# A change to a kernel

A Trainium2 kernel in Tile for eight cores. Each change is traced through the code before it is run; then its result is given, and at the end why.

## The inputs

From the reference program:

~~~python
kernel_name = 'mk_seq_postln_d1_jaxref_r4_f91004'
_drawn_inputs = setup_float32
def setup_float32(seed: int=0):
    np.random.seed(seed)
    _w = jnp.asarray
    def _L0_attn_setup():
        import jax, jax.numpy as jnp
        import numpy as np
        B_SZ, L, D, N, R = (2, 512, 512, 128, 128)
        key = jax.random.key(0)
        ks = jax.random.split(key, 8)
        s = lambda k, shape: jax.random.normal(k, shape, jnp.float32) * 0.02
        return {'x': jax.random.normal(ks[0], (B_SZ, L, D), jnp.float32), 'norm_w': jnp.ones((D,), jnp.float32), 'select_proj_w': s(ks[1], (D, D)), 'select_proj_b': jnp.zeros((D,), jnp.float32), 'select_gate': jnp.ones((D,), jnp.float32), 'x_proj_w': s(ks[2], (R + 2 * N, D)), 'dt_proj_w': s(ks[3], (D, R)), 'dt_proj_b': jnp.zeros((D,), jnp.float32), 'A_log': s(ks[4], (D, N)), 'D_param': jnp.ones((D,), jnp.float32), 'out_proj_w': s(ks[5], (D, D))}
    _L0_attn_in = _L0_attn_setup()
    def _L0_ffn_setup():
        import jax, jax.numpy as jnp
        import numpy as np
        DIM_IN = 512
        DIM_HIDDEN = 2048
        key = jax.random.key(0)
        k_x, k_g, k_u, k_d = jax.random.split(key, 4)
        s_in = 1.0 / np.sqrt(DIM_IN)
        s_hid = 1.0 / np.sqrt(DIM_HIDDEN)
        x = jax.random.normal(k_x, (4, 512, DIM_IN), dtype=jnp.float32)
        w_gate = jax.random.uniform(k_g, (DIM_HIDDEN, DIM_IN), jnp.float32, -s_in, s_in)
        w_up = jax.random.uniform(k_u, (DIM_HIDDEN, DIM_IN), jnp.float32, -s_in, s_in)
        w_down = jax.random.uniform(k_d, (DIM_IN, DIM_HIDDEN), jnp.float32, -s_hid, s_hid)
        return {'x': x, 'w_gate': w_gate, 'w_up': w_up, 'w_down': w_down}
    _L0_ffn_in = _L0_ffn_setup()
    _d = {'L0_attn_x': _L0_attn_in['x'], 'L0_attn_norm_w': _L0_attn_in['norm_w'], 'L0_attn_select_proj_w': _L0_attn_in['select_proj_w'], 'L0_attn_select_proj_b': _L0_attn_in['select_proj_b'], 'L0_attn_select_gate': _L0_attn_in['select_gate'], 'L0_attn_x_proj_w': _L0_attn_in['x_proj_w'], 'L0_attn_dt_proj_w': _L0_attn_in['dt_proj_w'], 'L0_attn_dt_proj_b': _L0_attn_in['dt_proj_b'], 'L0_attn_A_log': _L0_attn_in['A_log'], 'L0_attn_D_param': _L0_attn_in['D_param'], 'L0_attn_out_proj_w': _L0_attn_in['out_proj_w'], 'L0_ffn_w_gate': _L0_ffn_in['w_gate'], 'L0_ffn_w_up': _L0_ffn_in['w_up'], 'L0_ffn_w_down': _L0_ffn_in['w_down']}
    _x0 = _d['L0_attn_x']
    _d['L0_attn_x'] = jax.random.normal(jax.random.fold_in(jax.random.key(0), 1), (2, 1024, 512), dtype=_x0.dtype)
    del _x0
    return _d
def setup_float32(seed=0):
    import zlib
    import numpy as np
    out = dict(_drawn_inputs(seed))
    spreads = {'L0_attn_norm_w': (1.0, 0.2),
     'L0_attn_select_proj_b': (0.0, 0.8),
     'L0_attn_select_gate': (1.0, 0.6),
     'L0_attn_dt_proj_b': (0.0, 0.8),
     'L0_attn_D_param': (1.0, 0.2)}
    factors = {'L0_attn_dt_proj_w': 8.0, 'L0_attn_A_log': 38.692}
    for name, (base, spread) in spreads.items():
        noise = np.random.default_rng([zlib.crc32(name.encode()), seed]).standard_normal(out[name].shape)
        drawn = base * np.exp(spread * noise) if base else spread * noise
        out[name] = jnp.asarray(drawn.astype(out[name].dtype))
    for name, factor in factors.items():
        out[name] = (out[name] * factor).astype(out[name].dtype)
    return out
def setup_inputs():
    return {k: jnp.asarray(v).astype(jnp.bfloat16) for k, v in setup_float32(0).items()}
~~~

## The kernel

This version passes the check below.

~~~python
import concourse.bass as bass
from concourse import mybir
from concourse.kernels.custom_comms.mesh import tile_mesh_allgather_device, tile_mesh_alltoall_device
AF = mybir.ActivationFunctionType
ALU = mybir.AluOpType
F32 = mybir.dt.float32
BF = mybir.dt.bfloat16
PSUM = bass.MemoryType.PSUM
DRAM = bass.MemoryType.DRAM
L = 1024
NCH = 16
GROUP = [list(range(8))]
def input_shard_spec():
    q = ("core_b", "hbm")
    return {
        "L0_attn_dt_proj_w": (q, None),
        "L0_attn_dt_proj_b": (q,),
        "L0_attn_A_log": (q, None),
        "L0_attn_D_param": (q,),
    }
def kernel(tc, ins, outs):
    nc = tc.nc
    out = outs[0]
    M, A = ALU.mult, ALU.add
    x = ins["L0_attn_x"]
    pid = nc.partition_id()
    b = pid // 4
    q = pid % 4
    sg = dict(skip_group_check=True)
    from contextlib import ExitStack
    with ExitStack() as es:
        E = es.enter_context
        P1 = E(tc.tile_pool(name="persist", bufs=1))
        chp = E(tc.tile_pool(name="chain", bufs=4, space=PSUM))
        exp_ = E(tc.tile_pool(name="ex", bufs=2, space=PSUM))
        yp = E(tc.tile_pool(name="yp", bufs=1, space=PSUM))
        mp = E(tc.tile_pool(name="misc", bufs=1, space=PSUM))
        dp = E(tc.tile_pool(name="dscr", bufs=1, space=DRAM))
        def ch_tile(dt=F32):
            return chp.tile([128, 512], F32, name="ch", tag="ch") if dt == F32 else chp.tile([128, 1024], BF, name="chb", tag="ch")
        ident = P1.tile([128, 128], BF, name="ident")
        ones = P1.tile([128, 128], BF, name="ones")
        AM = P1.tile([128, 32, 128], BF, name="AM")
        dtb = P1.tile([128, L], BF, name="dtb")
        dt2 = P1.tile([128, 4, 2, 32], BF, name="dt2")
        Cb = P1.tile([128, L], BF, name="Cb")
        ybase = P1.tile([128, L], F32, name="ybase")
        wgT = P1.tile([128, 4, 2048], BF, name="wgT")
        wuT = P1.tile([128, 4, 2048], BF, name="wuT")
        wdT = P1.tile([128, 16, 512], BF, name="wdT")
        woT = P1.tile([128, 4, 512], BF, name="woT")
        xtok = P1.tile([64, 4, 512], BF, name="xtok")
        eps6 = P1.tile([128, 1], F32, name="eps6")
        mhalf = P1.tile([64, 1], F32, name="mhalf")
        uD = dp.tile([L, 128], BF, name="uD")
        bD = dp.tile([L, 128], BF, name="bD")
        nc.gpsimd.memset(ident[:], 0.0)
        nc.gpsimd.affine_select(out=ident[:], in_=ident[:], compare_op=ALU.not_equal, fill=1.0, base=0, pattern=[[-1, 128]], channel_multiplier=1)
        nc.vector.memset(ones[:], 1.0)
        nc.vector.memset(eps6[:], 1e-6)
        nc.vector.memset(mhalf[:], -0.5)
        with tc.tile_pool(name="pre", bufs=1) as pre:
            xT = pre.tile([128, 4, L], BF, name="xT")
            wsT = pre.tile([128, 4, 512], BF, name="wsT")
            wxT = pre.tile([128, 4, 384], BF, name="wxT")
            wdtT = pre.tile([128, 128], BF, name="wdtT")
            for k in range(4):
                nc.sync.dma_start_transpose(out=xT[:, k, :], in_=x[bass.ds(b, 1), :, k * 128:(k + 1) * 128].rearrange("o t d -> (o t) d"))
            for k in range(4):
                nc.sync.dma_start_transpose(out=wsT[:, k, :], in_=ins["L0_attn_select_proj_w"][:, k * 128:(k + 1) * 128])
            for k in range(4):
                nc.sync.dma_start_transpose(out=wxT[:, k, :], in_=ins["L0_attn_x_proj_w"][:, k * 128:(k + 1) * 128])
            nc.sync.dma_start_transpose(out=wdtT[:], in_=ins["L0_attn_dt_proj_w"][:, :])
            nw = pre.tile([128, 4], BF, name="nw")
            sb = pre.tile([128, 4], BF, name="sb")
            sgt = pre.tile([128, 4], BF, name="sgt")
            nwo = pre.tile([128, 1], BF, name="nwo")
            dpb = pre.tile([128, 1], BF, name="dpb")
            Dp = pre.tile([128, 1], BF, name="Dp")
            al = pre.tile([128, 128], BF, name="al")
            with nc.allow_non_contiguous_dma(reason="small vectors"):
                nc.scalar.dma_start(out=nw[:], in_=ins["L0_attn_norm_w"].rearrange("(k p) -> p k", p=128))
                nc.scalar.dma_start(out=sb[:], in_=ins["L0_attn_select_proj_b"].rearrange("(k p) -> p k", p=128))
                nc.scalar.dma_start(out=sgt[:], in_=ins["L0_attn_select_gate"].rearrange("(k p) -> p k", p=128))
                nc.scalar.dma_start(out=nwo[:], in_=ins["L0_attn_norm_w"][bass.ds(q * 128, 128)].rearrange("(p o) -> p o", o=1))
                nc.scalar.dma_start(out=dpb[:], in_=ins["L0_attn_dt_proj_b"].rearrange("(p o) -> p o", o=1))
                nc.scalar.dma_start(out=Dp[:], in_=ins["L0_attn_D_param"].rearrange("(p o) -> p o", o=1))
            nc.scalar.dma_start(out=al[:], in_=ins["L0_attn_A_log"][:, :])
            nc.scalar.preload_act_table_set("natural_log_exp_and_others")
            sq = pre.tile([128, 4, L], BF, name="sq")
            for k in range(4):
                nc.vector.tensor_tensor(sq[:, k, :], xT[:, k, :], xT[:, k, :], M)
            lnv = pre.tile([128, L], F32, name="lnv")
            rstd = pre.tile([128, L], BF, name="rstd")
            for h in range(2):
                hs = slice(h * 512, h * 512 + 512)
                ps = ch_tile()
                for k in range(4):
                    nc.tensor.matmul(ps[:], ones[:], sq[:, k, hs], start=(k == 0), stop=(k == 3))
                nc.scalar.activation(lnv[:, hs], ps[:], AF.Ln, bias=eps6[:], scale=1.0 / 512)
                nc.scalar.activation(rstd[:, hs], lnv[:, hs], AF.Exp, scale=-0.5)
            an = pre.tile([128, 128], F32, name="an")
            nc.scalar.activation(an[:], al[:], AF.Exp)
            mask = pre.tile([128, 32], F32, name="mask")
            nc.vector.tensor_reduce(mask[:], ident[:].rearrange("p (k r) -> p r k", k=4), axis=mybir.AxisListType.X, op=A)
            nc.vector.tensor_scalar(mask[:], mask[:], -1.0, None, M)
            for r in range(32):
                nc.vector.tensor_scalar(AM[:, r, :], an[:], mask[:, r:r + 1], None, M)
            xnr = pre.tile([128, 4, L], BF, name="xnr")
            for k in range(4):
                nc.vector.tensor_tensor(xnr[:, k, :], xT[:, k, :], rstd[:], M)
            nwf = pre.tile([128, 4], F32, name="nwf")
            nwh = pre.tile([128, 4], F32, name="nwh")
            nc.vector.tensor_copy(nwf[:], nw[:])
            nc.vector.tensor_scalar(nwh[:], nw[:], 0.5, None, M)
            for k in range(4):
                nc.vector.tensor_scalar(wsT[:, k, :], wsT[:, k, :], nwf[:, k:k + 1], None, M)
                nc.vector.tensor_scalar(wxT[:, k, :], wxT[:, k, :], nwh[:, k:k + 1], None, M)
            gh = pre.tile([128, 4], F32, name="gh")
            gb = pre.tile([128, 4], F32, name="gb")
            nc.vector.tensor_scalar(gh[:], sgt[:], 0.5, None, M)
            nc.vector.tensor_tensor(gb[:], gh[:], sb[:], M)
            th = pre.tile([128, 4, L], BF, name="th")
            xm = pre.tile([128, 4, L], BF, name="xm")
            for h in range(2):
                hs = slice(h * 512, h * 512 + 512)
                for m in range(4):
                    ps = ch_tile()
                    for k in range(4):
                        nc.tensor.matmul(ps[:], wsT[:, k, m * 128:(m + 1) * 128], xnr[:, k, hs], start=(k == 0), stop=(k == 3))
                    nc.scalar.activation(th[:, m, hs], ps[:], AF.Tanh, bias=gb[:, m:m + 1], scale=gh[:, m:m + 1])
                    nc.vector.scalar_tensor_tensor(xm[:, m, hs], th[:, m, hs], 1.0, xnr[:, m, hs], A, M)
            dr = pre.tile([128, L], BF, name="dr")
            Bb = pre.tile([128, L], BF, name="Bb")
            dtf = pre.tile([128, L], F32, name="dtf")
            dpbf = pre.tile([128, 1], F32, name="dpbf")
            nc.vector.tensor_copy(dpbf[:], dpb[:])
            for h in range(2):
                hs = slice(h * 512, h * 512 + 512)
                for j, dst in enumerate((dr, Bb, Cb)):
                    ps = ch_tile()
                    for k in range(4):
                        nc.tensor.matmul(ps[:], wxT[:, k, j * 128:(j + 1) * 128], xm[:, k, hs], start=(k == 0), stop=(k == 3))
                    if j == 0:
                        nc.vector.tensor_copy(dst[:, hs], ps[:])
                    else:
                        nc.scalar.activation(dst[:, hs], ps[:], AF.Copy)
                ps = ch_tile()
                nc.tensor.matmul(ps[:], wdtT[:], dr[:, hs], start=True, stop=True)
                nc.scalar.activation(dtf[:, hs], ps[:], AF.Softplus, bias=dpbf[:])
            nc.vector.tensor_copy(dtb[:], dtf[:])
            with nc.allow_low_precision(reason="bf16 exponents"):
                nc.vector.tensor_reduce(dt2[:, :, 0, :].rearrange("p c j -> p (c j)") if False else dt2[:, :, 0, :], dtf[:].rearrange("p (c j i) -> p c j i", c=4, i=8), axis=mybir.AxisListType.X, op=A)
            nc.vector.tensor_copy(dt2[:, :, 1, :], dtf[:].rearrange("p (c j i) -> p c j i", c=4, i=8)[:, :, :, 0])
            hnwo = pre.tile([128, 1], F32, name="hnwo")
            nc.vector.tensor_scalar(hnwo[:], nwo[:], 0.5, None, M)
            Df = pre.tile([128, 1], F32, name="Df")
            nc.vector.tensor_copy(Df[:], Dp[:])
            u = pre.tile([128, L], BF, name="u")
            nc.vector.scalar_tensor_tensor(u[:], xm[:, bass.ds(q, 1), :].rearrange("p o t -> p (o t)"), hnwo[:], dtf[:], M, M)
            for src, dstD in ((u, uD), (Bb, bD)):
                tp = ch_tile(BF)
                for k in range(8):
                    nc.tensor.transpose(tp[:, k * 128:(k + 1) * 128], src[:, k * 128:(k + 1) * 128], ident[:])
                tsb = pre.tile([128, 8, 128], BF, name="tsb", bufs=2)
                nc.vector.tensor_copy(tsb[:].rearrange("p a d -> p (a d)"), tp[:])
                nc.sync.dma_start(out=dstD[:, :].rearrange("(a p) d -> p a d", p=128), in_=tsb[:])
            cbp = pre.tile([128, L], BF, name="cbp")
            nc.vector.tensor_tensor(cbp[:], Cb[:], Bb[:], M)
            cbu = pre.tile([128, L], F32, name="cbu")
            for h in range(2):
                hs = slice(h * 512, h * 512 + 512)
                ps = ch_tile()
                nc.tensor.matmul(ps[:], ones[:], cbp[:, hs], start=True, stop=True)
                nc.vector.tensor_tensor(cbu[:, hs], ps[:], u[:, hs], M)
            nc.vector.scalar_tensor_tensor(ybase[:], xT[:, bass.ds(q, 1), :].rearrange("p o t -> p (o t)"), Df[:], cbu[:], M, A)
        for k in range(4):
            nc.sync.dma_start_transpose(out=woT[:, k, :], in_=ins["L0_attn_out_proj_w"][:, k * 128:(k + 1) * 128])
        for k in range(4):
            nc.sync.dma_start_transpose(out=wgT[:, k, :], in_=ins["L0_ffn_w_gate"][:, k * 128:(k + 1) * 128])
            nc.sync.dma_start_transpose(out=wuT[:, k, :], in_=ins["L0_ffn_w_up"][:, k * 128:(k + 1) * 128])
        for k in range(16):
            nc.sync.dma_start_transpose(out=wdT[:, k, :], in_=ins["L0_ffn_w_down"][:, k * 128:(k + 1) * 128])
        for bb in range(2):
            nc.sync.dma_start(out=xtok[32 * bb:32 * bb + 32, :, :], in_=x[bb].rearrange("(c r t) d -> r t c d", r=8, t=32)[bass.ds(pid, 1)].rearrange("o t c d -> (o t) c d"))
        ap_ = E(tc.tile_pool(name="ap", bufs=3))
        pap = E(tc.tile_pool(name="pap", bufs=2))
        winp = E(tc.tile_pool(name="win", bufs=2))
        wp = E(tc.tile_pool(name="wp", bufs=8))
        vmp = E(tc.tile_pool(name="vmp", bufs=2))
        mmp = E(tc.tile_pool(name="mmp", bufs=4))
        ysp = E(tc.tile_pool(name="ysp", bufs=2))
        fp = E(tc.tile_pool(name="fp", bufs=1))
        ybank = yp.tile([128, 512], F32, name="ybank")
        zer = P1.tile([128, 128], BF, name="zer")
        nc.vector.memset(zer[:], 0.0)
        nc.tensor.matmul(ybank[:], zer[:], dtb[:, 0:512], start=True, stop=True, **sg)
        a_t, pa_t, uw_t, bw_t, bank, ysb_t = {}, {}, {}, {}, {}, {}
        def e_pa(cc):
            pa = pap.tile([128, 32, 2, 128], BF, name="pa", tag="pa")
            pa_t[cc] = pa
            pv = pa[:].rearrange("p j s d -> p d s j")
            for rg in range(4):
                for qd in range(4):
                    ex = exp_.tile([128, 8, 2, 32], F32, name="ex", tag="ex")
                    for r8 in range(8):
                        r = rg * 8 + r8
                        nc.tensor.matmul(ex[:, r8, :, :], AM[32 * qd:32 * qd + 32, r, :], dt2[32 * qd:32 * qd + 32, cc, :, :], start=True, stop=True, **sg)
                    d0 = 32 * qd + 8 * rg
                    nc.scalar.activation(pv[:, d0:d0 + 8], ex[:], AF.Exp)
                    yield
        def e_a(c):
            at = ap_.tile([128, 7, 8, 128], BF, name="a", tag="a")
            a_t[c] = at
            av = at[:].rearrange("p i j d -> p d j i")
            dv = dtb[:, c * 64:(c + 1) * 64].rearrange("p (j i) -> p j i", i=8)
            for rg in range(4):
                for qd in range(4):
                    ex = exp_.tile([128, 8, 8, 8], F32, name="exa", tag="ex")
                    exv = ex[:].rearrange("p a b c -> p (a b c)")[:, 0:448].rearrange("p (d j i) -> p d j i", d=8, j=8)
                    for r8 in range(8):
                        r = rg * 8 + r8
                        nc.tensor.matmul(exv[:, r8], AM[32 * qd:32 * qd + 32, r, :], dv[32 * qd:32 * qd + 32, :, 1:8], start=True, stop=True, **sg)
                    d0 = 32 * qd + 8 * rg
                    nc.scalar.activation(av[:, d0:d0 + 8], exv, AF.Exp)
                    yield
        def load_win(c):
            uw = winp.tile([128, 16, 128], BF, name="uw", tag="uw")
            bw = winp.tile([128, 16, 128], BF, name="bw", tag="bw")
            for t, D in ((uw, uD), (bw, bD)):
                sv = D[c * 64:(c + 1) * 64, :].rearrange("(u j i e) d -> u e j i d", u=2, j=4, i=4)
                for un in range(2):
                    for e in range(2):
                        p0 = 64 * un + 32 * e
                        nc.sync.dma_start(out=t[p0:p0 + 1, :, :].rearrange("p (j i) d -> p j i d", j=4), in_=sv[un, e].unsqueeze(0))
            uw_t[c], bw_t[c] = uw, bw
        def bu(c, un, i, last):
            bk = ch_tile()
            bank[(c, un)] = bk
            p0 = 64 * un + 32 * (i % 2)
            for jj in range(4):
                s = jj * 4 + i // 2
                nc.tensor.matmul(bk[:, jj * 128:(jj + 1) * 128], bw_t[c][p0:p0 + 1, s, :], uw_t[c][p0:p0 + 1, s, :], start=(jj == 0), stop=True, **sg)
            return bk
        def ymm(c, j, i, src):
            t = c * 64 + j * 8 + i
            col = (c % 8) * 64 + j * 8 + i
            nc.tensor.matmul(ybank[:, col:col + 1], src, Cb[:, t:t + 1], start=False, stop=True, **sg)
        def chain(c):
            load_win(c)
            cur = [bu(c, 0, 0, False), bu(c, 1, 0, False)]
            yield
            for i in range(1, 8):
                for un in range(2):
                    w = wp.tile([128, 4, 128], BF, name="w", tag="w")
                    nc.vector.tensor_tensor(w[:], cur[un][:].rearrange("p (j d) -> p j d", j=4), a_t[c][:, i - 1, 4 * un:4 * un + 4, :], M)
                    nb = bu(c, un, i, i == 7)
                    nc.tensor.matmul(nb[:], ident[:], w[:].rearrange("p j d -> p (j d)"), start=False, stop=True, **sg)
                    cur[un] = nb
                    for jj in range(4):
                        ymm(c, 4 * un + jj, i, w[:, jj, :])
                    yield
        def hphase(c):
            cc = c // 4
            vm = vmp.tile([128, 2, 8, 128], BF, name="vm", tag="vm")
            for j in range(8):
                un, jj = j // 4, j % 4
                jg = (c % 4) * 8 + j
                if c == 0 and j == 0:
                    nc.vector.memset(vm[:, :, 0, :], 0.0)
                else:
                    pc, pj = (c, j - 1) if j > 0 else (c - 1, 7)
                    pb = hist[(pc, pj // 4)]
                    hv = pb[:, (pj % 4) * 128:(pj % 4) * 128 + 128].unsqueeze(1).broadcast_to([128, 2, 128])
                    nc.vector.tensor_tensor(vm[:, :, j, :], hv, pa_t[cc][:, jg, :, :], M)
                    bk = hist[(c, un)]
                    nc.tensor.matmul(bk[:, jj * 128:(jj + 1) * 128], ident[:], vm[:, 0, j, :], start=False, stop=True, **sg)
                    ymm(c, j, 7, vm[:, 0, j, :])
                    ymm(c, j, 0, vm[:, 1, j, :])
                yield
            prev = vm[:, 1, :, :]
            for i in range(1, 7):
                mt = mmp.tile([128, 8, 128], BF, name="m", tag="m")
                eng = nc.vector if (i == 6 and c % 2 == 1) else nc.gpsimd
                eng.tensor_tensor(mt[:], a_t[c][:, i - 1, :, :], prev, M)
                for j in range(8):
                    if not (c == 0 and j == 0):
                        ymm(c, j, i, mt[:, j, :])
                prev = mt[:]
                yield
            if c % 4 == 0:
                ysb_t[cc] = ysp.tile([128, 256], BF, name="ysb", tag="ysb")
            col = (c % 8) * 64
            nc.vector.tensor_tensor(ysb_t[cc][:, (c % 4) * 64:(c % 4) * 64 + 64], ybank[:, col:col + 64], ybase[:, c * 64:(c + 1) * 64], A)
            if c < 8:
                nc.vector.memset(ybank[:, col:col + 64], 0.0)
            yield
        def layernorm(dst, src):
            st = fp.tile([64, 6], F32, name="st", tag="st", bufs=2)
            mv = fp.tile([64, 2], F32, name="mv", tag="mv", bufs=2)
            rs = fp.tile([64, 1], F32, name="rs", tag="rs", bufs=2)
            nc.vector.bn_stats(st[:], src)
            nc.vector.bn_aggr(mv[:], st[:])
            nc.vector.tensor_scalar(rs[:], mv[:, 1:2], 1e-5, None, A)
            nc.gpsimd.tensor_tensor(rs[:], rs[:], mhalf[:], ALU.pow)
            nc.vector.tensor_scalar(dst, src, mv[:, 0:1], rs[:], ALU.subtract, M)
        def post(cc):
            rc = ysp.tile([128, 8, 32], BF, name="rc", tag="rc")
            tile_mesh_alltoall_device(tc, rc[:], ysb_t[cc][:].rearrange("p (s t) -> p s t", s=8), replica_groups=GROUP)
            yield
            rc2 = fp.tile([128, 4, 2, 32], BF, name="rc2", tag="rc2", bufs=2)
            nc.vector.tensor_copy(rc2[:], rc[:].rearrange("p (b k) t -> p k b t", b=2))
            po = mp.tile([64, 512], F32, name="po", tag="mi")
            for k in range(4):
                lt = rc2[:, k].rearrange("p b t -> p (b t)")
                nc.tensor.matmul(po[:], lt, woT[:, k, :], start=(k == 0), stop=(k == 3))
            r = fp.tile([64, 512], F32, name="r", tag="r", bufs=1)
            nc.vector.tensor_tensor(r[:], po[:], xtok[:, cc, :], A)
            yield
            h1 = fp.tile([64, 512], BF, name="h1", tag="h1", bufs=1)
            layernorm(h1[:], r[:])
            yield
            tp = mp.tile([128, 4, 256], BF, name="tp", tag="mi")
            for k in range(4):
                nc.tensor.transpose(tp[:, k, 0:64], h1[:, k * 128:(k + 1) * 128], ident[0:64, 0:64])
            hT = fp.tile([128, 4, 64], BF, name="hT", tag="hT", bufs=2)
            nc.vector.tensor_copy(hT[:], tp[:, :, 0:64])
            yield
            gT = fp.tile([128, 16, 64], BF, name="gT", tag="gT", bufs=1)
            for pc in range(4):
                gu = mp.tile([128, 2, 4, 64], F32, name="gu", tag="mi")
                for w, wt in enumerate((wgT, wuT)):
                    for ht in range(4):
                        hh = pc * 4 + ht
                        for k in range(4):
                            nc.tensor.matmul(gu[:, w, ht, :], wt[:, k, hh * 128:(hh + 1) * 128], hT[:, k, :], start=(k == 0), stop=(k == 3), **sg)
                        yield
                t1 = fp.tile([128, 4, 64], F32, name="t1", tag="t1", bufs=1)
                t2 = fp.tile([128, 4, 64], F32, name="t2", tag="t2", bufs=1)
                nc.scalar.activation(t1[:], gu[:, 0], AF.Tanh, scale=0.5)
                nc.vector.scalar_tensor_tensor(t2[:], t1[:], 1.0, gu[:, 0], A, M)
                nc.vector.scalar_tensor_tensor(gT[:, pc * 4:pc * 4 + 4, :], t2[:], 0.5, gu[:, 1], M, M)
                yield
            pd = mp.tile([64, 512], F32, name="pd", tag="mi")
            for hh in range(16):
                nc.tensor.matmul(pd[:], gT[:, hh, :], wdT[:, hh, :], start=(hh == 0), stop=(hh == 15))
                yield
            r2 = fp.tile([64, 512], F32, name="r2", tag="r", bufs=1)
            nc.vector.tensor_tensor(r2[:], pd[:], h1[:], A)
            ot = fp.tile([64, 512], BF, name="ot", tag="ot", bufs=1)
            layernorm(ot[:], r2[:])
            yield
            ev = fp.tile([64, 8, 512], BF, name="ev", tag="ev", bufs=1)
            tile_mesh_allgather_device(tc, ev[:], ot[:], "R p f -> S p R f", replica_groups=GROUP)
            for bb in range(2):
                nc.sync.dma_start(out=out[bb, cc * 256:(cc + 1) * 256, :].rearrange("(r t) d -> t r d", r=8), in_=ev[32 * bb:32 * bb + 32, :, :])
            yield
        hist = bank
        def run(*gens):
            gens = [g for g in gens]
            while gens:
                for g in list(gens):
                    try:
                        next(g)
                    except StopIteration:
                        gens.remove(g)
        posts = []
        def post_slices(n):
            for _ in range(n):
                while posts:
                    try:
                        next(posts[0])
                        break
                    except StopIteration:
                        posts.pop(0)
                yield
        run(e_pa(0))
        run(e_a(0))
        run(e_a(1))
        for c in range(NCH + 1):
            gens = []
            if c < NCH:
                gens.append(chain(c))
            if c > 0:
                gens.append(hphase(c - 1))
            if c % 4 == 2 and c // 4 + 1 < 4:
                gens.append(e_pa(c // 4 + 1))
            if c + 2 < NCH:
                gens.append(e_a(c + 2))
            gens.append(post_slices(20))
            run(*gens)
            if c > 0 and (c - 1) % 4 == 3:
                posts.append(post((c - 1) // 4))
        while posts:
            run(posts.pop(0))
~~~

## The check

Each version is built for the chip and then run in the instruction-level simulator with its race detector on. The run must end, and the outputs must be finite and agree with the reference within bounds. A version can fail by a data race, a semaphore race, a deadlock, NaN or inf, wrong values, a read of memory that it has not written, or a refusal by the build. The simulator fills memory that was never written with NaN and refuses most reads of bytes that still belong to an earlier tile. Tile gives a tile its slot at its first write; tiles of one tag take their slots in the order in which the code first writes them, while other ready work may be reordered; a deadlock over slots is found when the kernel is built. The race detector takes semaphore waits and drains, with what follows from them, as order. Queue order serves between TensorE's matmuls and transposes, except in the row-tile case below; on another engine it does not order a compute instruction's write after an earlier compute instruction's read, whatever the distance. It also counts as data races, when nothing orders them, two engines on one PSUM bank and 32-partition quadrant, reads included; two matmuls from different row tiles of one tiling mode into one bank and quadrant; and two Pool instructions in which different Q7 cores both read or both write the same 16 partitions, the cores being counted from each operand's start partition. A wait on an engine's compute instruction covers its earlier compute instructions. Most reads of SBUF or PSUM bytes last written under another tensor's name are refused, padding included.

## Change 1, to the kernel above

~~~diff
--- before.py
+++ after.py
@@ -32,9 +32,8 @@
         E = es.enter_context
         P1 = E(tc.tile_pool(name="persist", bufs=1))
         chp = E(tc.tile_pool(name="chain", bufs=4, space=PSUM))
-        exp_ = E(tc.tile_pool(name="ex", bufs=2, space=PSUM))
+        exp_ = E(tc.tile_pool(name="ex", bufs=3, space=PSUM))
         yp = E(tc.tile_pool(name="yp", bufs=1, space=PSUM))
-        mp = E(tc.tile_pool(name="misc", bufs=1, space=PSUM))
         dp = E(tc.tile_pool(name="dscr", bufs=1, space=DRAM))
         def ch_tile(dt=F32):
             return chp.tile([128, 512], F32, name="ch", tag="ch") if dt == F32 else chp.tile([128, 1024], BF, name="chb", tag="ch")
@@ -44,16 +43,16 @@
         dtb = P1.tile([128, L], BF, name="dtb")
         dt2 = P1.tile([128, 4, 2, 32], BF, name="dt2")
         Cb = P1.tile([128, L], BF, name="Cb")
-        ybase = P1.tile([128, L], F32, name="ybase")
+        ybase = P1.tile([128, L], BF, name="ybase")
         wgT = P1.tile([128, 4, 2048], BF, name="wgT")
         wuT = P1.tile([128, 4, 2048], BF, name="wuT")
         wdT = P1.tile([128, 16, 512], BF, name="wdT")
         woT = P1.tile([128, 4, 512], BF, name="woT")
-        xtok = P1.tile([64, 4, 512], BF, name="xtok")
         eps6 = P1.tile([128, 1], F32, name="eps6")
         mhalf = P1.tile([64, 1], F32, name="mhalf")
-        uD = dp.tile([L, 128], BF, name="uD")
-        bD = dp.tile([L, 128], BF, name="bD")
+        uD = [dp.tile([128, 32, 128], BF, name=f"uD{i}") for i in range(3)]
+        BT = P1.tile([128, 8, 128], BF, name="BT")
+        uT = P1.tile([128, 8, 128], BF, name="uT")
         nc.gpsimd.memset(ident[:], 0.0)
         nc.gpsimd.affine_select(out=ident[:], in_=ident[:], compare_op=ALU.not_equal, fill=1.0, base=0, pattern=[[-1, 128]], channel_multiplier=1)
         nc.vector.memset(ones[:], 1.0)
@@ -86,6 +85,10 @@
                 nc.scalar.dma_start(out=dpb[:], in_=ins["L0_attn_dt_proj_b"].rearrange("(p o) -> p o", o=1))
                 nc.scalar.dma_start(out=Dp[:], in_=ins["L0_attn_D_param"].rearrange("(p o) -> p o", o=1))
             nc.scalar.dma_start(out=al[:], in_=ins["L0_attn_A_log"][:, :])
+            zt = pre.tile([128, 4096], BF, name="zt")
+            nc.gpsimd.memset(zt[:], 0.0)
+            for i in range(3):
+                nc.gpsimd.dma_start(out=uD[i][:, :, :].rearrange("p s d -> p (s d)"), in_=zt[:])
             nc.scalar.preload_act_table_set("natural_log_exp_and_others")
             sq = pre.tile([128, 4, L], BF, name="sq")
             for k in range(4):
@@ -150,7 +153,7 @@
                 nc.scalar.activation(dtf[:, hs], ps[:], AF.Softplus, bias=dpbf[:])
             nc.vector.tensor_copy(dtb[:], dtf[:])
             with nc.allow_low_precision(reason="bf16 exponents"):
-                nc.vector.tensor_reduce(dt2[:, :, 0, :].rearrange("p c j -> p (c j)") if False else dt2[:, :, 0, :], dtf[:].rearrange("p (c j i) -> p c j i", c=4, i=8), axis=mybir.AxisListType.X, op=A)
+                nc.vector.tensor_reduce(dt2[:, :, 0, :], dtf[:].rearrange("p (c j i) -> p c j i", c=4, i=8), axis=mybir.AxisListType.X, op=A)
             nc.vector.tensor_copy(dt2[:, :, 1, :], dtf[:].rearrange("p (c j i) -> p c j i", c=4, i=8)[:, :, :, 0])
             hnwo = pre.tile([128, 1], F32, name="hnwo")
             nc.vector.tensor_scalar(hnwo[:], nwo[:], 0.5, None, M)
@@ -158,13 +161,11 @@
             nc.vector.tensor_copy(Df[:], Dp[:])
             u = pre.tile([128, L], BF, name="u")
             nc.vector.scalar_tensor_tensor(u[:], xm[:, bass.ds(q, 1), :].rearrange("p o t -> p (o t)"), hnwo[:], dtf[:], M, M)
-            for src, dstD in ((u, uD), (Bb, bD)):
+            for src, dst in ((u, uT), (Bb, BT)):
                 tp = ch_tile(BF)
                 for k in range(8):
                     nc.tensor.transpose(tp[:, k * 128:(k + 1) * 128], src[:, k * 128:(k + 1) * 128], ident[:])
-                tsb = pre.tile([128, 8, 128], BF, name="tsb", bufs=2)
-                nc.vector.tensor_copy(tsb[:].rearrange("p a d -> p (a d)"), tp[:])
-                nc.sync.dma_start(out=dstD[:, :].rearrange("(a p) d -> p a d", p=128), in_=tsb[:])
+                nc.vector.tensor_copy(dst[:].rearrange("p a d -> p (a d)"), tp[:])
             cbp = pre.tile([128, L], BF, name="cbp")
             nc.vector.tensor_tensor(cbp[:], Cb[:], Bb[:], M)
             cbu = pre.tile([128, L], F32, name="cbu")
@@ -181,120 +182,108 @@
             nc.sync.dma_start_transpose(out=wuT[:, k, :], in_=ins["L0_ffn_w_up"][:, k * 128:(k + 1) * 128])
         for k in range(16):
             nc.sync.dma_start_transpose(out=wdT[:, k, :], in_=ins["L0_ffn_w_down"][:, k * 128:(k + 1) * 128])
-        for bb in range(2):
-            nc.sync.dma_start(out=xtok[32 * bb:32 * bb + 32, :, :], in_=x[bb].rearrange("(c r t) d -> r t c d", r=8, t=32)[bass.ds(pid, 1)].rearrange("o t c d -> (o t) c d"))
-        ap_ = E(tc.tile_pool(name="ap", bufs=3))
+        ap_ = E(tc.tile_pool(name="ap", bufs=4))
         pap = E(tc.tile_pool(name="pap", bufs=2))
         winp = E(tc.tile_pool(name="win", bufs=2))
-        wp = E(tc.tile_pool(name="wp", bufs=8))
-        vmp = E(tc.tile_pool(name="vmp", bufs=2))
+        wp = E(tc.tile_pool(name="wp", bufs=5))
+        vmp = E(tc.tile_pool(name="vmp", bufs=3))
         mmp = E(tc.tile_pool(name="mmp", bufs=4))
+        hp = E(tc.tile_pool(name="hp", bufs=3))
         ysp = E(tc.tile_pool(name="ysp", bufs=2))
         fp = E(tc.tile_pool(name="fp", bufs=1))
         ybank = yp.tile([128, 512], F32, name="ybank")
         zer = P1.tile([128, 128], BF, name="zer")
         nc.vector.memset(zer[:], 0.0)
         nc.tensor.matmul(ybank[:], zer[:], dtb[:, 0:512], start=True, stop=True, **sg)
-        a_t, pa_t, uw_t, bw_t, bank, ysb_t = {}, {}, {}, {}, {}, {}
-        def e_pa(cc):
-            pa = pap.tile([128, 32, 2, 128], BF, name="pa", tag="pa")
-            pa_t[cc] = pa
-            pv = pa[:].rearrange("p j s d -> p d s j")
-            for rg in range(4):
-                for qd in range(4):
-                    ex = exp_.tile([128, 8, 2, 32], F32, name="ex", tag="ex")
-                    for r8 in range(8):
-                        r = rg * 8 + r8
-                        nc.tensor.matmul(ex[:, r8, :, :], AM[32 * qd:32 * qd + 32, r, :], dt2[32 * qd:32 * qd + 32, cc, :, :], start=True, stop=True, **sg)
-                    d0 = 32 * qd + 8 * rg
-                    nc.scalar.activation(pv[:, d0:d0 + 8], ex[:], AF.Exp)
-                    yield
-        def e_a(c):
-            at = ap_.tile([128, 7, 8, 128], BF, name="a", tag="a")
-            a_t[c] = at
-            av = at[:].rearrange("p i j d -> p d j i")
-            dv = dtb[:, c * 64:(c + 1) * 64].rearrange("p (j i) -> p j i", i=8)
-            for rg in range(4):
-                for qd in range(4):
-                    ex = exp_.tile([128, 8, 8, 8], F32, name="exa", tag="ex")
-                    exv = ex[:].rearrange("p a b c -> p (a b c)")[:, 0:448].rearrange("p (d j i) -> p d j i", d=8, j=8)
-                    for r8 in range(8):
-                        r = rg * 8 + r8
-                        nc.tensor.matmul(exv[:, r8], AM[32 * qd:32 * qd + 32, r, :], dv[32 * qd:32 * qd + 32, :, 1:8], start=True, stop=True, **sg)
-                    d0 = 32 * qd + 8 * rg
-                    nc.scalar.activation(av[:, d0:d0 + 8], exv, AF.Exp)
-                    yield
-        def load_win(c):
-            uw = winp.tile([128, 16, 128], BF, name="uw", tag="uw")
-            bw = winp.tile([128, 16, 128], BF, name="bw", tag="bw")
-            for t, D in ((uw, uD), (bw, bD)):
-                sv = D[c * 64:(c + 1) * 64, :].rearrange("(u j i e) d -> u e j i d", u=2, j=4, i=4)
-                for un in range(2):
-                    for e in range(2):
-                        p0 = 64 * un + 32 * e
-                        nc.sync.dma_start(out=t[p0:p0 + 1, :, :].rearrange("p (j i) d -> p j i d", j=4), in_=sv[un, e].unsqueeze(0))
-            uw_t[c], bw_t[c] = uw, bw
-        def bu(c, un, i, last):
-            bk = ch_tile()
-            bank[(c, un)] = bk
-            p0 = 64 * un + 32 * (i % 2)
+        NU = 32
+        a_t, pa_t, U_t, ysb_t = {}, {}, {}, {}
+        ubank, bbt, vmt, Ht, mcur = {}, {}, {}, {}, {}
+        ylist = []
+        def load_u(tb):
+            rg = uD[tb % 3]
+            for qd in range(4):
+                nc.sync.dma_start(out=diag(rg, qd), in_=uT[32 * qd:32 * qd + 32, tb, :])
+            U = winp.tile([128, 32, 128], BF, name="U", tag="U")
+            nc.sync.dma_start(out=U[:], in_=rg[:, :, :])
+            U_t[tb] = U
+        def diag(rg, qd):
+            v = rg[32 * qd:32 * qd + 32, :, :]
+            return bass.AP(v.tensor, v.offset, [[32 * 128 + 128, 32], [1, 128]])
+        def e_bank(kind, c, qd, rg):
+            if kind == "a":
+                ex = exp_.tile([128, 8, 8, 8], F32, name="exa", tag="ex")
+                exv = ex[:].rearrange("p a b c -> p (a b c)")[:, 0:448].rearrange("p (d j i) -> p d j i", d=8, j=8)
+                rhs = dtb[32 * qd:32 * qd + 32, c * 64:(c + 1) * 64].rearrange("p (j i) -> p j i", i=8)[:, :, 1:8]
+                av = a_t[c][:].rearrange("p i j d -> p d j i")
+            else:
+                ex = exp_.tile([128, 8, 2, 32], F32, name="exp", tag="ex")
+                exv = ex[:]
+                rhs = dt2[32 * qd:32 * qd + 32, c, :, :]
+                av = pa_t[c][:].rearrange("p j s d -> p d s j")
+            d0 = 32 * qd + 8 * rg
+            for r8 in range(8):
+                r = rg * 8 + r8
+                yield lambda r8=r8, r=r: nc.tensor.matmul(exv[:, r8], AM[32 * qd:32 * qd + 32, r, :], rhs, start=True, stop=True, **sg)
+            yield lambda: nc.scalar.activation(av[:, d0:d0 + 8], exv, AF.Exp)
+        def e_emit(banks):
+            gens = [list(e_bank(*bk)) for bk in banks]
+            for k in range(8):
+                for g in gens:
+                    g[k]()
+            for g in gens:
+                g[8]()
+        def bu(u, i):
+            bk = chp.tile([128, 512], F32, name="ch", tag="ch")
+            qd = u % 4
+            Uv = U_t[u // 4][32 * qd:32 * qd + 32].rearrange("p (j i) d -> p i j d", i=8)[:, i]
+            nc.tensor.matmul(bk[:].rearrange("p (j d) -> p j d", j=4), BT[32 * qd:32 * qd + 32, u // 4, :], Uv, start=True, stop=True, **sg)
+            return bk
+        def ymm(u, jj, i, src):
+            t = u * 32 + jj * 8 + i
+            col = t % 512
+            nc.tensor.matmul(ybank[:, col:col + 1], src, Cb[:, t:t + 1], start=False, stop=True, **sg)
+        def chain_op(u, i, nb):
+            w = wp.tile([128, 4, 128], BF, name="w", tag="w")
+            nc.vector.tensor_tensor(w[:], ubank[u][:].rearrange("p (j d) -> p j d", j=4), a_t[u // 2][:, i - 1, 4 * (u % 2):4 * (u % 2) + 4, :], M)
+            nc.tensor.matmul(nb[:], ident[:], w[:].rearrange("p j d -> p (j d)"), start=False, stop=True, **sg)
+            ubank[u] = nb
             for jj in range(4):
-                s = jj * 4 + i // 2
-                nc.tensor.matmul(bk[:, jj * 128:(jj + 1) * 128], bw_t[c][p0:p0 + 1, s, :], uw_t[c][p0:p0 + 1, s, :], start=(jj == 0), stop=True, **sg)
-            return bk
-        def ymm(c, j, i, src):
-            t = c * 64 + j * 8 + i
-            col = (c % 8) * 64 + j * 8 + i
-            nc.tensor.matmul(ybank[:, col:col + 1], src, Cb[:, t:t + 1], start=False, stop=True, **sg)
-        def chain(c):
-            load_win(c)
-            cur = [bu(c, 0, 0, False), bu(c, 1, 0, False)]
-            yield
-            for i in range(1, 8):
-                for un in range(2):
-                    w = wp.tile([128, 4, 128], BF, name="w", tag="w")
-                    nc.vector.tensor_tensor(w[:], cur[un][:].rearrange("p (j d) -> p j d", j=4), a_t[c][:, i - 1, 4 * un:4 * un + 4, :], M)
-                    nb = bu(c, un, i, i == 7)
-                    nc.tensor.matmul(nb[:], ident[:], w[:].rearrange("p j d -> p (j d)"), start=False, stop=True, **sg)
-                    cur[un] = nb
-                    for jj in range(4):
-                        ymm(c, 4 * un + jj, i, w[:, jj, :])
-                    yield
-        def hphase(c):
-            cc = c // 4
-            vm = vmp.tile([128, 2, 8, 128], BF, name="vm", tag="vm")
-            for j in range(8):
-                un, jj = j // 4, j % 4
-                jg = (c % 4) * 8 + j
-                if c == 0 and j == 0:
-                    nc.vector.memset(vm[:, :, 0, :], 0.0)
-                else:
-                    pc, pj = (c, j - 1) if j > 0 else (c - 1, 7)
-                    pb = hist[(pc, pj // 4)]
-                    hv = pb[:, (pj % 4) * 128:(pj % 4) * 128 + 128].unsqueeze(1).broadcast_to([128, 2, 128])
-                    nc.vector.tensor_tensor(vm[:, :, j, :], hv, pa_t[cc][:, jg, :, :], M)
-                    bk = hist[(c, un)]
-                    nc.tensor.matmul(bk[:, jj * 128:(jj + 1) * 128], ident[:], vm[:, 0, j, :], start=False, stop=True, **sg)
-                    ymm(c, j, 7, vm[:, 0, j, :])
-                    ymm(c, j, 0, vm[:, 1, j, :])
-                yield
-            prev = vm[:, 1, :, :]
-            for i in range(1, 7):
-                mt = mmp.tile([128, 8, 128], BF, name="m", tag="m")
-                eng = nc.vector if (i == 6 and c % 2 == 1) else nc.gpsimd
-                eng.tensor_tensor(mt[:], a_t[c][:, i - 1, :, :], prev, M)
-                for j in range(8):
-                    if not (c == 0 and j == 0):
-                        ymm(c, j, i, mt[:, j, :])
-                prev = mt[:]
-                yield
-            if c % 4 == 0:
-                ysb_t[cc] = ysp.tile([128, 256], BF, name="ysb", tag="ysb")
-            col = (c % 8) * 64
-            nc.vector.tensor_tensor(ysb_t[cc][:, (c % 4) * 64:(c % 4) * 64 + 64], ybank[:, col:col + 64], ybase[:, c * 64:(c + 1) * 64], A)
-            if c < 8:
-                nc.vector.memset(ybank[:, col:col + 64], 0.0)
-            yield
+                ylist.append((u, jj, i, w[:, jj, :]))
+            if i == 7:
+                bb = hp.tile([128, 4, 128], BF, name="bb", tag="bb")
+                nc.scalar.activation(bb[:].rearrange("p j d -> p (j d)"), nb[:], AF.Copy)
+                bbt[u] = bb
+        def h_vm(u, jj):
+            if jj == 0:
+                vmt[u] = vmp.tile([128, 2, 4, 128], BF, name="vm", tag="vm")
+            vm = vmt[u]
+            if u == 0 and jj == 0:
+                nc.vector.memset(vm[:, :, 0, :], 0.0)
+                return
+            jg = (u % 8) * 4 + jj
+            hv = Ht["h"][:].unsqueeze(1).broadcast_to([128, 2, 128])
+            nc.vector.tensor_tensor(vm[:, :, jj, :], hv, pa_t[u // 8][:, jg, :, :], M)
+            ylist.append((u, jj, 7, vm[:, 0, jj, :]))
+            ylist.append((u, jj, 0, vm[:, 1, jj, :]))
+        def h_add(u, jj):
+            H = hp.tile([128, 128], BF, name="H", tag="H")
+            nc.vector.tensor_tensor(H[:], vmt[u][:, 0, jj, :], bbt[u][:, jj, :], A)
+            Ht["h"] = H
+        def m_op(u, i):
+            mt = mmp.tile([128, 4, 128], BF, name="m", tag="m")
+            prev = vmt[u][:, 1, :, :] if i == 1 else mcur[u][:]
+            eng = nc.vector if (i == 6 and u % 2 == 1) else nc.gpsimd
+            eng.tensor_tensor(mt[:], a_t[u // 2][:, i - 1, 4 * (u % 2):4 * (u % 2) + 4, :], prev, M)
+            mcur[u] = mt
+            for jj in range(4):
+                if not (u == 0 and jj == 0):
+                    ylist.append((u, jj, i, mt[:, jj, :]))
+        def evac(cc):
+            ysb_t[cc] = ysp.tile([128, 256], BF, name="ysb", tag="ysb")
+            col = (cc % 2) * 256
+            nc.vector.tensor_tensor(ysb_t[cc][:], ybank[:, col:col + 256], ybase[:, cc * 256:(cc + 1) * 256], A)
+            if cc < 2:
+                nc.vector.memset(ybank[:, col:col + 256], 0.0)
         def layernorm(dst, src):
             st = fp.tile([64, 6], F32, name="st", tag="st", bufs=2)
             mv = fp.tile([64, 2], F32, name="mv", tag="mv", bufs=2)
@@ -305,22 +294,25 @@
             nc.gpsimd.tensor_tensor(rs[:], rs[:], mhalf[:], ALU.pow)
             nc.vector.tensor_scalar(dst, src, mv[:, 0:1], rs[:], ALU.subtract, M)
         def post(cc):
+            xtok = fp.tile([64, 512], BF, name="xtok", tag="xtok", bufs=1)
+            for bb in range(2):
+                nc.sync.dma_start(out=xtok[32 * bb:32 * bb + 32, :], in_=x[bb].rearrange("(c r t) d -> c r t d", r=8, t=32)[cc][bass.ds(pid, 1)].rearrange("o t d -> (o t) d"))
             rc = ysp.tile([128, 8, 32], BF, name="rc", tag="rc")
             tile_mesh_alltoall_device(tc, rc[:], ysb_t[cc][:].rearrange("p (s t) -> p s t", s=8), replica_groups=GROUP)
             yield
             rc2 = fp.tile([128, 4, 2, 32], BF, name="rc2", tag="rc2", bufs=2)
             nc.vector.tensor_copy(rc2[:], rc[:].rearrange("p (b k) t -> p k b t", b=2))
-            po = mp.tile([64, 512], F32, name="po", tag="mi")
+            po = exp_.tile([64, 512], F32, name="po", tag="ex")
             for k in range(4):
                 lt = rc2[:, k].rearrange("p b t -> p (b t)")
                 nc.tensor.matmul(po[:], lt, woT[:, k, :], start=(k == 0), stop=(k == 3))
             r = fp.tile([64, 512], F32, name="r", tag="r", bufs=1)
-            nc.vector.tensor_tensor(r[:], po[:], xtok[:, cc, :], A)
+            nc.vector.tensor_tensor(r[:], po[:], xtok[:], A)
             yield
             h1 = fp.tile([64, 512], BF, name="h1", tag="h1", bufs=1)
             layernorm(h1[:], r[:])
             yield
-            tp = mp.tile([128, 4, 256], BF, name="tp", tag="mi")
+            tp = exp_.tile([128, 4, 256], BF, name="tp", tag="ex")
             for k in range(4):
                 nc.tensor.transpose(tp[:, k, 0:64], h1[:, k * 128:(k + 1) * 128], ident[0:64, 0:64])
             hT = fp.tile([128, 4, 64], BF, name="hT", tag="hT", bufs=2)
@@ -328,7 +320,7 @@
             yield
             gT = fp.tile([128, 16, 64], BF, name="gT", tag="gT", bufs=1)
             for pc in range(4):
-                gu = mp.tile([128, 2, 4, 64], F32, name="gu", tag="mi")
+                gu = exp_.tile([128, 2, 4, 64], F32, name="gu", tag="ex")
                 for w, wt in enumerate((wgT, wuT)):
                     for ht in range(4):
                         hh = pc * 4 + ht
@@ -341,7 +333,7 @@
                 nc.vector.scalar_tensor_tensor(t2[:], t1[:], 1.0, gu[:, 0], A, M)
                 nc.vector.scalar_tensor_tensor(gT[:, pc * 4:pc * 4 + 4, :], t2[:], 0.5, gu[:, 1], M, M)
                 yield
-            pd = mp.tile([64, 512], F32, name="pd", tag="mi")
+            pd = exp_.tile([64, 512], F32, name="pd", tag="ex")
             for hh in range(16):
                 nc.tensor.matmul(pd[:], gT[:, hh, :], wdT[:, hh, :], start=(hh == 0), stop=(hh == 15))
                 yield
@@ -350,46 +342,124 @@
             ot = fp.tile([64, 512], BF, name="ot", tag="ot", bufs=1)
             layernorm(ot[:], r2[:])
             yield
-            ev = fp.tile([64, 8, 512], BF, name="ev", tag="ev", bufs=1)
+            ev = dp.tile([64, 8, 512], BF, name=f"ev{cc}")
             tile_mesh_allgather_device(tc, ev[:], ot[:], "R p f -> S p R f", replica_groups=GROUP)
             for bb in range(2):
                 nc.sync.dma_start(out=out[bb, cc * 256:(cc + 1) * 256, :].rearrange("(r t) d -> t r d", r=8), in_=ev[32 * bb:32 * bb + 32, :, :])
             yield
-        hist = bank
-        def run(*gens):
-            gens = [g for g in gens]
-            while gens:
-                for g in list(gens):
-                    try:
-                        next(g)
-                    except StopIteration:
-                        gens.remove(g)
+        def chunk_banks(kind, c):
+            return [(kind, c, qd, rg) for rg in range(4) for qd in range(4)]
+        equeue = []
+        for cc in range(4):
+            for c in range(4 * cc, 4 * cc + 4):
+                equeue += chunk_banks("a", c)
+                if c == 4 * cc:
+                    equeue += chunk_banks("p", cc)
+        allocated = set()
+        def e_alloc(bk):
+            kind, c = bk[0], bk[1]
+            if (kind, c) in allocated:
+                return
+            allocated.add((kind, c))
+            if kind == "a":
+                a_t[c] = ap_.tile([128, 7, 8, 128], BF, name="a", tag="a")
+            else:
+                pa_t[c] = pap.tile([128, 32, 2, 128], BF, name="pa", tag="pa")
+        def e_step(n, busy):
+            take = []
+            for _ in range(n):
+                if not equeue:
+                    break
+                win = [bk for bk in equeue[:8] if bk[:2] == equeue[0][:2]]
+                best = None
+                for bk in win:
+                    if bk[2] not in busy and all(bk[2] != t[2] for t in take):
+                        best = bk
+                        break
+                best = best or win[0]
+                equeue.remove(best)
+                take.append(best)
+            for bk in take:
+                e_alloc(bk)
+            for k in range(0, len(take), 2):
+                e_emit(take[k:k + 2])
         posts = []
-        def post_slices(n):
-            for _ in range(n):
-                while posts:
-                    try:
-                        next(posts[0])
-                        break
-                    except StopIteration:
-                        posts.pop(0)
-                yield
-        run(e_pa(0))
-        run(e_a(0))
-        run(e_a(1))
-        for c in range(NCH + 1):
-            gens = []
-            if c < NCH:
-                gens.append(chain(c))
-            if c > 0:
-                gens.append(hphase(c - 1))
-            if c % 4 == 2 and c // 4 + 1 < 4:
-                gens.append(e_pa(c // 4 + 1))
-            if c + 2 < NCH:
-                gens.append(e_a(c + 2))
-            gens.append(post_slices(20))
-            run(*gens)
-            if c > 0 and (c - 1) % 4 == 3:
-                posts.append(post((c - 1) // 4))
-        while posts:
-            run(posts.pop(0))
+        def post_slice():
+            while posts:
+                g, s0 = posts[0]
+                if step[0] < s0:
+                    return
+                try:
+                    next(g)
+                    return
+                except StopIteration:
+                    posts.pop(0)
+        step = [0]
+        load_u(0)
+        load_u(1)
+        for _ in range(16):
+            e_step(2, ())
+        nb_of = {}
+        nsteps = 4 * (NU - 1) + 20
+        ecount = 32.0
+        with tc.manual_schedule(engines={mybir.EngineType.PE, mybir.EngineType.DVE, mybir.EngineType.Activation, mybir.EngineType.Pool}):
+            for s in range(nsteps):
+                step[0] = s
+                ph = s % 4
+                u0, u1 = s // 4, s // 4 - 1
+                act = []
+                if u0 < NU:
+                    act.append((u0, ph))
+                if 0 <= u1 < NU:
+                    act.append((u1, ph + 4))
+                act.sort(key=lambda z: -z[1])
+                if u0 < NU and u0 % 4 == 1 and ph == 0 and 1 <= u0 // 4 and u0 // 4 + 1 < 8:
+                    load_u(u0 // 4 + 1)
+                for (u, i) in act:
+                    nb = bu(u, i)
+                    if i == 0:
+                        ubank[u] = nb
+                    else:
+                        nb_of[u] = nb
+                nE = (5 * (s + 1)) // 2 - (5 * s) // 2
+                e_step(nE, [u % 4 for u, _ in act])
+                yl = list(ylist)
+                ylist.clear()
+                uh = s // 4 - 2
+                ops = [(u, i) for (u, i) in act if i > 0]
+                half = len(yl) // 2
+                for k, (u, i) in enumerate(ops):
+                    chain_op(u, i, nb_of[u])
+                    if k == 0 and 0 <= uh < NU:
+                        h_vm(uh, ph)
+                    for yy in (yl[:half] if k == 0 else yl[half:]):
+                        ymm(*yy)
+                if not ops and 0 <= uh < NU:
+                    h_vm(uh, ph)
+                if len(ops) == 0:
+                    for yy in yl:
+                        ymm(*yy)
+                elif len(ops) == 1:
+                    for yy in yl[half:]:
+                        ymm(*yy)
+                if 0 <= uh < NU:
+                    h_add(uh, ph)
+                um = s // 4 - 3
+                if 0 <= um < NU:
+                    for i in ((1, 2), (3,), (4, 5), (6,))[ph]:
+                        m_op(um, i)
+                if um >= 1 and (um - 1) % 8 == 7 and ph == 1:
+                    cc = (um - 1) // 8
+                    evac(cc)
+                    posts.append((post(cc), s if cc == 3 else s))
+                post_slice()
+            if ylist:
+                for yy in ylist:
+                    ymm(*yy)
+                ylist.clear()
+            if 3 not in ysb_t:
+                evac(3)
+                posts.append((post(3), 0))
+            step[0] = 10 ** 6
+            while posts:
+                post_slice()
~~~

### Trace

1. The diff, hunk by hunk.
 - PSUM: `ex` grows from 2 to 3 bufs and `misc` is dropped, so 4+3+1 = 8 banks.
 - Persist: `ybase` becomes BF and `xtok` leaves. `uD` becomes three DRAM regions [128,32,128]. `BT` and `uT` are new.
 - Prologue: `zt` zeros are sent to the regions from gpsimd, and the transposes now land in `uT`/`BT`.
 - Pools: `ap` 4, `wp` 5, `vmp` 3, new `hp` (bb, H).
 - Scan: units of 32 tokens; `bu` is one K=32 matmul against a diagonal U; the carry `H` is in SBUF.
 - Post: its PSUM tiles move to tag `ex`, xtok is per cc, `ev` is in DRAM.
 - Driver: `equeue`, `e_step`, and a step loop under `manual_schedule`.

2. SBUF in bytes.
 - Persist: 256+256+8192+2048+512+2048+2048+3·16384+4096+2048+2048+256 = 72960.
 - ap 57344, pap 32768, U 16384, w 5120, vm 6144, m 4096, hp 3072+768, ysp 2048.
 - fp: rc2 1024, r 2048, h1 1024, hT 1024, gT 2048, t1 1024, t2 1024, ot 1024, xtok 1024 = 11264.
 - The total is 211968, plus about 256 for the small tiles at 32-byte padding: 212224. The Trainium skill's SBUF page gives about 208 KiB usable, 212992. It fits by under 1 KiB, and the `pre` pool (about 82 KiB) closes before the later pools open.

3. Does the diagonal hold the right data? Row 32qd+k of a region starts at (32qd+k)·4096, and `[[32 * 128 + 128, 32], [1, 128]]` adds k·128, so token k goes to slot k. Other slots hold the zeros from `zt`. Reuse at tb%3 rewrites the same diagonal. `bu` picks slot 8j+i of quadrant qd = u%4, so the product is B[n,t]·u[t,d] for t = 32u+8j+i, since the other 31 rows contribute zero. The zero write, diagonal writes and U load are Tile accesses on one tensor, so they are ordered, provided that the hand-made AP on `v.tensor` is tracked like a slice; it names the same tensor.

4. U slots (2). `load_u(tb+1)` runs at step 16tb+4. U[tb-1] is last read by unit 4tb-1, i=7, at step 4(4tb-1)+7 = 16tb+3. The last read is one step earlier, so the slot comes free.

5. Chain banks (4). At a step with both units active, at most two old banks are read and two new ones are filled. The banks before those are released by the previous step's DVE multiply, or by the ACT copy for i=7, both issued earlier. `bu` has start=True and covers all 512 columns; the identity matmul then accumulates on set bits. The K=32 and K=128 matmuls are of different tiling modes, and reuse of a bank by another quadrant waits on its reader.

6. Is `a` written before it is read? The initial 32 banks are a0 and p0. Later banks come at 2.5 a step: a1 ends at step 6 (needed 9), a5 at 38 (needed 41), a7 at 51 (needed 57), and the pattern repeats every 32 steps. p1 ends at 31, needed at 40; p2 begins at 57, after p0's last read at 39.

7. `a` slots (4). a4 needs a0's slot. a0's last reader is `m_op(1, 6)` at step 19. Cumulative banks are 47 after step 18 and 50 after step 19, so a4's first exp is issued in step 19 before that reader. Does this lock? ACT stalls at a4's exp. PE has already issued the matmuls, and the step's DVE work (`chain_op` for units 3 and 4, `h_vm(2,3)`, `h_add(2,3)`) uses bb[2] from step 15 and a1/a2, nothing behind the stalled ACT. `m_op(1, 6)` has u odd, so it is on DVE, and mt5 came from Pool at step 18. It runs, a0 is released, ACT goes on. The bb copy queued behind the stall is first wanted at step 20.

8. The same meeting at step 51 (a8 against a4) with post(0) live. Post(0) starts at 45, so `gu` holds one ex slot from step 49 to 57. Step 51 takes a7's last bank and two of a8. The pair fills the two free slots, a7's exp needs nothing blocked and frees its slot, and the third tile takes it. PE then reaches the chain matmuls, DVE reaches the m_op, and ACT resumes. Step 83 is alike, with gu of pc 3 live. Tile draws from a free pool, so a long-held gu or pd does not block in rotation.

9. Small rings.
 - w: two from the last step remain until their ymm and two are new, 4 of 5.
 - vm: written at 4u+8..11 and read to 4u+13, within 3.
 - bb: written at 4u+7 and read through 4u+11, two live of 3.
 - m: at most two per step, their ymm issued next step before the new m_op, within 4.
 - ysb: evac at 45, 77, 109, 141; post(1)'s alltoall at about step 104 frees slot 1 before 141.

10. ybank. Evac(cc) at step 32cc+45 follows the ymm of unit 8cc+7's m6 (issued at 32cc+44). The first ymm of block cc+2 comes after step 32cc+65, past the memset. Bits were set over all 512 columns by the zero matmul, and the PSUM page says VectorE writes leave them alone, so sums start from the zeroed data. With one op in a step, `yl[half:]` is emitted by its own branch; with none, the whole list. No term is lost or doubled.

11. Arithmetic of the carry. Unit 0, block 0 sets vm to 0, so H = bb. Later H = h·exp(A·Σdt) + bb, in bf16 instead of an fp32 PSUM sum. The rounding per block decays with the state; ybase in bf16 adds a rounding of similar size to ysb's own. No index error appears.

12. Legality. H, m and vm operands are SBUF; Pool touches no PSUM. xtok is written by two DMAs before the add. `ev` as a DRAM target of the all-gather rests on a helper whose body is not printed. Each `ev{cc}` has its own name and is written before the out DMA.

13. Weighing: the riskiest new access is a4's exp in step 19 (and 51, 83), closed by `eng = nc.vector if (i == 6 and u % 2 == 1)` and a DVE stream free of the stalled ACT. What remains is the 1 KiB of SBUF slack, the hand-built AP and the unprinted gather. No traced fault stands, so the forecast is a pass.

Verdict before the run: it passes the check (chance of passing: 75 in 100).

### Result

The version passed the check.

## Why change 1 passed

A near version deadlocked:

~~~text
concourse.bass_interp.DeadlockException: Deadlock detected!
Tile xtok_8154 (needed by I-8155, InstDMACopy from kernel.py::299) is waiting for a slot of tag 'xtok' (without tag= or offset=, a tile's tag is its name) of pool 'fp' (bufs=1); all of that tag's slots are held by xtok_6698.
Tile exa_3512 (needed by I-3515, InstMatmult from kernel.py::226) is waiting for a slot of tag 'ex' of pool 'ex' (bufs=3); all of that tag's slots are held by exa_3510, exa_3511, gu_3445.
[cut]
~~~

From that version to this one:

~~~diff
--- before.py
+++ after.py
@@ -382,6 +382,6 @@
             for bk in take:
                 e_alloc(bk)
-            if take:
-                e_emit(take)
+            for k in range(0, len(take), 2):
+                e_emit(take[k:k + 2])
         posts = []
         def post_slice():
~~~

The easiest place to break is the three-slot `ex` tag, now shared with `post`. `gu` is first written in one slice and read only after its eighth `yield`. So for about nine steps one slot waits for matmuls that PE issues later.

`nE` alternates between 2 and 3. `e_emit` issues matmul k of every bank before k+1 of any, and the exps come last. A group therefore needs all its slots at once.

`for k in range(0, len(take), 2):` with `e_emit(take[k:k + 2])` keeps a group to two banks. The two free slots serve it, both exps are issued, and a third bank follows when one of them frees a slot.

The near version called `e_emit(take)`. Its message shows the lock: `exa_3512` waits while `exa_3510`, `exa_3511` and `gu_3445` hold `ex`. The first matmul of the third bank sits on PE ahead of the second matmul of the other two and ahead of the rest of `gu`, so no holder can finish. Likely this is step 51, the first three-bank step with `gu` live. The `xtok` line is likely a consequence.

The rule comes from the code's `bufs=3` and issue order, and from the message.

On a chip. No chip run of this version is shown, and a pass in the simulator leaves that open.

The trace in hindsight. Step 8 decided it: "The pair fills the two free slots" with `gu` holding the third. It never asked what three interleaved banks would do, and step 13 ranked a4's exp as riskiest instead.

Step 2, "about 82 KiB": the printed `pre` tiles come to about 78.5 KiB. Step 9, "read to 4u+13": vm's last reads, `m_op(u, 1)` and the last ymm, fall in step 4u+12. Step 9, "about step 104": post(0)'s slices run from 45 to 102, so post(1) starts at 103. None of these alters a conclusion.

Step 12 rested on an unprinted helper. The pass settles, for build and simulator, the SBUF slack (about 600 bytes), the hand-built AP and the DRAM gather.

To carry over. When PSUM tiles of long-lived slices join a tag used by interleaved matmul groups, and `manual_schedule` fixes PE's order, count the slots the largest group must hold before its first reader is issued, plus those held by tiles whose remaining matmuls are queued later, or whose reader is queued behind the group's own readers on an engine that `manual_schedule` also orders; the sum must fit `bufs`.
